# A change to a kernel

A Trainium2 kernel in raw Bass for eight cores. Each change is traced through the code before it is run; then its result is given, and at the end why.

## The inputs

From the reference program:

~~~python
kernel_name = 'mk_cond_resid_d2_seqx_r8_51d876'
~~~

The reference program's inputs, by name, type and shape, before any split over the cores:

~~~text
x: float32 [8, 128, 256]
cond_2048: float32 [8, 256]
L0_cond_Wq: float32 [128, 128]
L0_cond_Wo: float32 [128, 128]
L1_cond_ada_w: float32 [256, 1536]
L1_cond_ada_b: float32 [1536]
L1_cond_qkv_w: float32 [256, 6144]
L1_cond_qkv_b: float32 [6144]
L1_cond_out_w: float32 [2048, 256]
L1_cond_out_b: float32 [256]
L1_cond_ffn_w1: float32 [256, 1024]
L1_cond_ffn_b1: float32 [1024]
L1_cond_ffn_w2: float32 [1024, 256]
L1_cond_ffn_b2: float32 [256]
~~~

## The kernel

This version passes the check below.

~~~python
from contextlib import ExitStack
import concourse.bass as bass
from concourse import mybir
F32 = mybir.dt.float32
F32R = mybir.dt.float32r
ALU = mybir.AluOpType
ACT = mybir.ActivationFunctionType
AX = mybir.AxisListType
P = 128
CORES = 8
T = 256
D = 128
NH0, DK = 8, 16
NH1, DH = 16, 128
DIM, INNER, MLP = T, NH1 * DH, 4 * T
KT = DIM // P
NEG = 1e30
LN_EPS = 1e-6
HEAD_ROWS = 32
MASK_ROW = DK
MAX_ROW = DK + 1
TILES = 2
TILE_HEADS = NH0 // TILES
HALF_SCALE1 = float(DH) ** -0.25
ROW = 32
ROWS = P // ROW
PAIRS = NH1 // 2
HPG = 4
GROUPS = NH1 // HPG
MB = MLP // P
AT = 4
V_STEPS = (0, 3, 5)
V_RAW, V_RING = 3, 2
SPLIT_MB = MB - 2
FIRST_BUSY, LN_BUSY = 6, (3, 3)
X_IN, W_REP, ROLES = 0, T, T + TILES * P
FRONT = ROLES + 3
MASK, TEMB, ADA_B, QKV_B, B1 = 0, T, T + 2, T + 14, T + 62
TABLE = T + 70
def row_roles():
    import numpy as np
    t = np.zeros((P, 3), np.float32)
    for j in range(TILE_HEADS):
        o = j * HEAD_ROWS
        t[o:o + DK, 0] = DK ** -0.5
        t[o + MASK_ROW] = NEG, -NEG, 1.0
        t[o + MAX_ROW, 1] = 1.0
    return t
def build_program(nc, front, table, rows, wo_t, ada_w, w_qk, w_v, w_out, w_1, w_2, out):
    ctx = ExitStack()
    with ctx:
        def sb(name, shape, dt=F32):
            return ctx.enter_context(nc.sbuf_tensor(name, shape, dt))
        semaphores = {}
        def s(name):
            if name not in semaphores:
                semaphores[name] = ctx.enter_context(nc.semaphore("s_" + name))
            return semaphores[name]
        head = sb("head", [P, FRONT])
        x_in = head[:, X_IN:X_IN + T]
        w_rep = head[:, W_REP:ROLES].rearrange("p (g n) -> p g n", g=TILES)
        w_q = head[:, W_REP:ROLES].rearrange("p (h r) -> p h r", r=HEAD_ROWS)[:, :, 0:DK]
        role = head[:, ROLES:ROLES + 3]
        tab = sb("tab", [P, TABLE])
        mask_bc = tab[:, MASK:MASK + T]
        row_b = sb("row_b", [P, 2, P])
        temb = tab[:, TEMB:TEMB + KT]
        qkv_b = tab[:, QKV_B:QKV_B + 3 * NH1]
        ident = sb("ident", [P, P])
        ada = sb("ada", [P, 3, KT, 2 * DIM])
        temb_wide = sb("temb_wide", [P, KT, ROW])
        mod_rows = sb("mod_rows", [P, 2, P])
        gate_rows = sb("gate_rows", [P, 2, P])
        mod = sb("mod", [P, 8])
        mod_b = sb("mod_b", [P, 8])
        gate_bc = sb("gate_bc", [P, 2, DIM])
        epsilon = sb("epsilon", [P, 1])
        stats = sb("stats", [P, 2, 6])
        moments = sb("moments", [P, 2, 2])
        deviation = sb("deviation", [P, 2])
        rstd = sb("rstd", [P, 2])
        w_o = sb("w_o", [P, 2, 2, P])
        ones_c = sb("ones_c", [P, 2, 32])
        ones = nc.const_aps.tensor(1.0, [P, P], F32)
        left = sb("left", [P, TILES, T])
        right = sb("right", [P, TILES, T])
        left_max = sb("left_max", [P, TILES, T])
        max_cols = sb("max_cols", [P, TILES, 2, P])
        v_cols = sb("v_cols", [P, 2, NH0, 2, 32])
        inv_sum0 = sb("inv_sum0", [P, 2, P])
        context0 = sb("context0", [P, 2, P])
        xm = sb("xm", [P, DIM])
        exp0 = sb("exp0", [P, NH0, 2, T])
        w1 = exp0[:, 0:4, :, :].rearrange("p h k t -> p (h k t)").rearrange("p (k n) -> p k n", k=KT)
        w2 = exp0[:, 4:8, :, :].rearrange("p h k t -> p (h k t)").rearrange("p (m n) -> p m n", m=MB)
        wqk = sb("wqk", [P, PAIRS, KT, 4, DH])
        wv = sb("wv", [P, V_RAW, KT, HPG * DH])
        wv_h = sb("wv_h", [P, V_RING, KT, HPG * DH], F32R)
        wv_l = sb("wv_l", [P, V_RING, KT, HPG * DH], F32R)
        wo = sb("wo", [P, GROUPS, HPG, DIM])
        x1_h = sb("x1_h", [P, KT, D], F32R)
        x1_l = sb("x1_l", [P, KT, D], F32R)
        w2_h = sb("w2_h", [P, MB, DIM], F32R)
        w2_l = sb("w2_l", [P, MB, DIM], F32R)
        qk = sb("qk", [P, 2, 4, D])
        v_sb = sb("v_sb", [P, 2, HPG * DH])
        nmax1 = sb("nmax1", [P, 2, 2])
        qk_b = sb("qk_b", [P, 2 * NH1])
        sum1 = sb("sum1", [P, 2, 2])
        inv1 = sb("inv1", [P, 2, 2])
        x2 = sb("x2", [P, DIM])
        warm = sb("warm", [P, 4])
        xn = sb("xn", [P, DIM])
        x1 = sb("x1", [P, KT, D])
        x2_t = sb("x2_t", [P, KT, D])
        result = sb("result", [P, DIM])
        prob = sb("prob", [P, 2, 2, D])
        prob_t = sb("prob_t", [P, 2, 2 * D])
        at = sb("at", [P, AT, 2, D])
        x_gate = sb("x_gate", [P, DIM])
        x_base = sb("x_base", [P, DIM])
        hidden = sb("hidden", [P, MB, D])
        hidden_h = sb("hidden_h", [P, MB, D], F32R)
        hidden_l = sb("hidden_l", [P, MB, D], F32R)
        psum = ctx.enter_context(nc.psum_tensor("psum", [P, 8, 512], F32))
        banks = [psum[:, i, :] for i in range(8)]
        bank_z, bank_values, bank_warm = banks[4:6], banks[6], banks[7]
        bank_out0, bank_sums, bank_context = banks[0], (banks[1], banks[3]), (banks[2], banks[4])
        bank_rows, bank_mod, bank_gates = (banks[6], banks[3], banks[6]), (banks[6], banks[5]), [banks[i] for i in (3, 5, 7, 2)]
        bank_x1 = (banks[4], banks[1])
        bank_qk = (banks[6], banks[1])
        bank_v = banks[2]
        bank_s = banks[3:5]
        bank_t, bank_o = (banks[5], banks[6]), banks[7]
        bank_a = [banks[0]] * (PAIRS - 2) + [banks[1], banks[2]]
        bank_x2 = banks[3:5]
        bank_h = [banks[i] for i in (6, 1, 2, 5)]
        bank_f = banks[0]
        def three(pe, dst, ah, al, bh, bl, start, stop):
            pe.matmul(dst, al, bh, start=start, stop=False)
            pe.matmul(dst, ah, bl, start=False, stop=False)
            return pe.matmul(dst, ah, bh, start=False, stop=stop)
        def ln_moments(dve, l, src, ready, count):
            dve.wait_ge(ready, count)
            dve.bn_stats(stats[:, l, :], src).then_inc(s(f"ln_sums{l}"), 1)
            dve.wait_ge(s(f"ln_sums{l}"), 1)
            dve.bn_aggr(moments[:, l, :], stats[:, l, :]).then_inc(s(f"ln_moments{l}"), 1)
        def ln_deviation(act, l):
            if l == 0:
                act.wait_ge(s("epsilon"), 1)
            act.wait_ge(s(f"ln_moments{l}"), 1)
            act.activation(deviation[:, l:l + 1], moments[:, l, 1:2], ACT.Sqrt, bias=epsilon[:, :]).then_inc(s(f"ln_deviation{l}"), 1)
        def ln_normal(dve, l, src):
            dve.wait_ge(s(f"ln_deviation{l}"), 1)
            dve.reciprocal(rstd[:, l:l + 1], deviation[:, l:l + 1]).then_inc(s(f"ln_rstd{l}"), 1)
            dve.wait_ge(s(f"ln_rstd{l}"), 1)
            for k in range(KT):
                half = slice(k * P, (k + 1) * P)
                dve.tensor_scalar(xn[:, half], src[:, half], moments[:, l, 0:1], rstd[:, l:l + 1],
                                  ALU.subtract, ALU.mult).then_inc(s(f"ln_normal{l}"), 1)
        def ln_turn(pe, l, bank):
            for k in range(KT):
                pe.wait_ge(s(f"ln_normal{l}"), k + 1)
                pe.transpose(bank[k][:, 0:P], xn[:, k * P:(k + 1) * P], ident[:, :]).then_inc(s(f"ln_turned{l}"), 1)
        def ln_modulate_act(act, l, k, bank, dst):
            act.wait_ge(s("modulation"), l + 1)
            act.wait_ge(s(f"ln_turned{l}"), k + 1)
            act.activation(dst[:, k, :], bank[k][:, 0:P], ACT.Identity, bias=mod[:, 4 * l + k:4 * l + k + 1],
                           scale=mod[:, 4 * l + 2 + k:4 * l + 3 + k]).then_inc(s(f"ln_modulated{l}_{k}"), 1)
        def ln_modulate_dve(dve, l, k, bank, dst):
            dve.wait_ge(s("modulation"), l + 1)
            dve.wait_ge(s(f"ln_turned{l}"), k + 1)
            dve.tensor_scalar(dst[:, k, :], bank[k][:, 0:P], mod[:, 4 * l + 2 + k:4 * l + 3 + k], mod[:, 4 * l + k:4 * l + k + 1],
                              ALU.mult, ALU.add).then_inc(s(f"ln_modulated{l}_{k}"), 1)
        blk = ctx.enter_context(nc.Block())
        @blk.sync
        def _(sp):
            def load_ada(part):
                sp.dma_start(ada[:, part, :, :].rearrange("p k n -> p (k n)"), ada_w[part]).then_inc(s(f"ld_ada{part}"), 16)
            def load_qk(p):
                sp.dma_start(wqk[:, p, :, :, :].rearrange("p k w n -> p (k w n)"), w_qk[p])\
                  .then_inc(s(f"ld_qk{p}"), 16)
            def load_chunk(what, g):
                if what == "v" and g >= V_RAW:
                    sp.wait_ge(s("wv_split"), 2 * (g - V_RAW + 1))
                dst = (wv[:, g % V_RAW, :, :] if what == "v" else wo[:, g, :, :]).rearrange("p a n -> p (a n)")
                sp.dma_start(dst, (w_v if what == "v" else w_out)[g]).then_inc(s(f"ld_{what}{g}"), 16)
            sp.dma_start(head[:, :], front).then_inc(s("ld_front"), 16)
            sp.dma_start(tab[:, :], table).then_inc(s("ld_table"), 16)
            sp.wait_ge(s("ld_front"), 16)
            load_ada(0)
            sp.dma_start(w_o[:, :, :, :], wo_t).then_inc(s("ld_w_o"), 16)
            load_qk(0)
            load_ada(1)
            load_qk(1)
            load_chunk("v", 0)
            sp.dma_start(row_b[:, :, :].rearrange("p a n -> p (a n)"), rows).then_inc(s("ld_rows"), 16)
            load_chunk("o", 0)
            load_qk(2)
            load_chunk("v", 1)
            load_qk(3)
            load_chunk("o", 1)
            load_qk(4)
            load_chunk("v", 2)
            load_ada(2)
            sp.wait_ge(s("weighed"), 2)
            sp.wait_ge(s("qk_biased"), 2)
            sp.dma_start(w2.rearrange("p m n -> p (m n)"), w_2).then_inc(s("ld_w2"), 16)
            sp.wait_ge(s("qk_biased"), 3)
            load_qk(5)
            load_chunk("o", 2)
            sp.wait_ge(s("qk_biased"), 4)
            load_qk(6)
            load_chunk("v", 3)
            sp.wait_ge(s("qk_biased"), 5)
            load_qk(7)
            load_chunk("o", 3)
            sp.wait_ge(s("qk_biased"), 6)
            sp.dma_start(w1.rearrange("p k n -> p (k n)"), w_1).then_inc(s("ld_w1"), 16)
            sp.wait_ge(s("result"), 1)
            sp.dma_start(out, result[:, :]).then_inc(s("stored"), 16)
            sp.wait_ge(s("stored"), 16)
        @blk.gpsimd
        def _(pool):
            pool.memset(ident[:, :], 0.0).then_inc(s("zeroed"), 1)
            pool.memset(ones_c[:, :, :], 0.0).then_inc(s("zeroed"), 1)
            pool.wait_ge(s("zeroed"), 2)
            pool.affine_select(out=ident[:, :], in_=ident[:, :], compare_op=ALU.not_equal, fill=1.0, base=0,
                               pattern=[[-1, P]], channel_multiplier=1).then_inc(s("constants"), 1)
            for a in range(2):
                pool.memset(ones_c[:, a, 16 * a:16 * a + 16], 1.0).then_inc(s("constants"), 1)
            pool.memset(max_cols[:, :, :, :], 0.0).then_inc(s("max_columns_zeroed"), 1)
            pool.memset(v_cols[:, :, :, :, :], 0.0).then_inc(s("value_columns_zeroed"), 1)
            pool.memset(epsilon[:, :], LN_EPS).then_inc(s("epsilon"), 1)
            pool.wait_ge(s("ld_table"), 16)
            for l in range(2):
                last = pool.tensor_scalar(mod_b[:, 4 * l:4 * l + 4], tab[:, ADA_B + 6 * l:ADA_B + 6 * l + 4], 1.0, 0.0,
                                          ALU.mult, ALU.add)
            last.then_inc(s("mod_b_copied"), 1)
            pool.wait_ge(s("mod_b_copied"), 1)
            scales = mod_b[:, :].rearrange("p (l i) -> p l i", l=2)[:, :, 2:4]
            pool.tensor_scalar(scales, scales, 1.0, None, ALU.add).then_inc(s("mod_b"), 1)
            pool.tensor_scalar(temb_wide[:, :, :], temb[:, :].unsqueeze(2).to_broadcast([P, KT, ROW]), 1.0, None, ALU.mult)\
                .then_inc(s("temb_wide"), 1)
            pool.tensor_scalar(qk_b[:, :].rearrange("p (h w) -> p w h", w=2),
                               qkv_b[:, 0:2 * NH1].rearrange("p (w h) -> p w h", w=2), HALF_SCALE1, None, ALU.mult)                .then_inc(s("qk_bias"), 1)
            pool.wait_ge(s("rows_read"), 2)
            pool.tensor_tensor(gate_rows[:, 1, :], gate_rows[:, 0, :], row_b[:, 1, :], ALU.mult).then_inc(s("gate_bias_rows"), 1)
            def wv_low(g):
                for k in range(KT):
                    pool.wait_ge(s("wv_high"), 2 * g + k + 1)
                    pool.tensor_tensor(wv_l[:, g % V_RING, k, :], wv[:, g % V_RAW, k, :], wv_h[:, g % V_RING, k, :].bitcast(F32), ALU.subtract)\
                        .then_inc(s("wv_split"), 1)
            def gate_wo(g):
                pool.wait_ge(s(f"ld_o{g}"), 16)
                for i in range(2):
                    two = slice(2 * i, 2 * i + 2)
                    pool.tensor_tensor(wo[:, g, two, :], wo[:, g, two, :],
                                       gate_bc[:, 0, :].unsqueeze(1).to_broadcast([P, 2, DIM]), ALU.mult)\
                        .then_inc(s("weights_gated"), 1)
            def gate_w2(i):
                two = slice(2 * i, 2 * i + 2)
                pool.tensor_tensor(w2[:, two, :], w2[:, two, :], gate_bc[:, 1, :].unsqueeze(1).to_broadcast([P, 2, DIM]),
                                   ALU.mult).then_inc(s("w2_gated"), 1)
            wv_low(0)
            pool.wait_ge(s("gates"), ROWS)
            gate_wo(0)
            wv_low(1)
            gate_wo(1)
            wv_low(2)
            pool.wait_ge(s("ld_w2"), 16)
            for i in range(MB // 2):
                gate_w2(i)
            gate_wo(2)
            wv_low(3)
            gate_wo(3)
            for i in range(SPLIT_MB // 2):
                two = slice(2 * i, 2 * i + 2)
                pool.wait_ge(s("w2_high"), i + 1)
                pool.tensor_tensor(w2_l[:, two, :], w2[:, two, :], w2_h[:, two, :].bitcast(F32), ALU.subtract)\
                    .then_inc(s("w2_split"), 1)
            pool.wait_ge(s("ln_modulated1_0"), 1)
            pool.tensor_tensor(x_base[:, :], x_base[:, :], x2[:, :], ALU.add).then_inc(s("x_base"), 1)
        @blk.tensor
        def _(pe):
            def keep_busy(n, bank):
                for _ in range(n):
                    pe.matmul(bank[:, 0:P], ones, ones, start=True, stop=True)
            def queries(g):
                if g == 0:
                    pe.wait_ge(s("ld_front"), 16)
                pe.matmul(bank_z[g][:, 0:T], w_rep[:, g, :], x_in[:, :], start=True, stop=True).then_inc(s("queries"), 1)
            def values():
                for k in range(2):
                    mm = pe.matmul(bank_values[:, k * P:(k + 1) * P], x_in[:, k * P:(k + 1) * P], w_q,
                                   start=True, stop=True)
                mm.then_inc(s("values"), 1)
            def scores_qk(g):
                pe.wait_ge(s("right"), g + 1)
                for k in range(2):
                    for j in range(TILE_HEADS):
                        o = HEAD_ROWS * j
                        if g == 1 and k == 0 and j == 2:
                            pe.wait_ge(s("value_columns"), 1)
                        mm = pe.matmul(banks[TILE_HEADS * g + j][:, k * T:(k + 1) * T],
                                       left[o:o + MAX_ROW, g, k * P:(k + 1) * P], right[o:o + MAX_ROW, g, :],
                                       start=True, stop=True)
                        if k == 1:
                            mm.then_inc(s("scores_q"), 1)
            def max_rows(g):
                pe.wait_ge(s("row_max"), TILE_HEADS * (g + 1))
                if g == 0:
                    pe.wait_ge(s("constants"), 3)
                for k in range(2):
                    mm = pe.transpose(banks[TILE_HEADS * g][:, k * P:(k + 1) * P], max_cols[:, g, k, :], ident[:, :])
                mm.then_inc(s("max_rows"), 1)
            def scores_kq(g):
                pe.wait_ge(s("left_with_max"), g + 1)
                for k in range(2):
                    for j in range(TILE_HEADS):
                        o = HEAD_ROWS * j
                        mm = pe.matmul(banks[TILE_HEADS * g + j][:, k * T:(k + 1) * T],
                                       right[o:o + MAX_ROW + 1, g, k * P:(k + 1) * P],
                                       left_max[o:o + MAX_ROW + 1, g, :], start=True, stop=True)
                        if k == 1:
                            mm.then_inc(s("scores_k"), 1)
            def rows_of(part, last=True):
                if part == 0:
                    pe.wait_ge(s("temb_wide"), 1)
                pe.wait_ge(s(f"ld_ada{part}"), 16)
                for k in range(KT):
                    for j in range(ROWS):
                        mm = pe.matmul(bank_rows[part][ROW * j:ROW * (j + 1), 0:P], temb_wide[:, k, :],
                                       ada[:, part, k, j * P:(j + 1) * P], start=(k == 0), stop=(last and k == KT - 1))
                if last:
                    mm.then_inc(s("rows"), 1)
            def gate_rows_of():
                rows_of(1, last=False)
                pe.wait_ge(s("ld_rows"), 16)
                for j in range(ROWS):
                    mm = pe.matmul(bank_rows[1][ROW * j:ROW * (j + 1), 0:P], ones[ROW * j:ROW * j + 1, 0:ROW],
                                   row_b[ROW * j:ROW * j + 1, 0, :], start=False, stop=True)
                mm.then_inc(s("rows"), 1)
            def turn_modulation(l):
                pe.wait_ge(s("rows_read"), 1 if l == 0 else 3)
                pe.transpose(bank_mod[l][:, 0:P], mod_rows[:, l, :], ident[:, :]).then_inc(s("modulation_turned"), 1)
            def spread():
                pe.wait_ge(s("rows_read"), 2)
                pe.wait_ge(s("gate_bias_rows"), 1)
                for a in range(2):
                    for j in range(ROWS):
                        mm = pe.matmul(bank_gates[j][:, a * P:(a + 1) * P], ones[ROW * j:ROW * j + 1, :],
                                       gate_rows[ROW * j:ROW * j + 1, a, :], start=True, stop=True)
                mm.then_inc(s("spread"), 1)
            def weigh(bank, a, k, columns):
                for half in range(2):
                    for j in range(4):
                        h = 4 * a + j
                        mm = pe.matmul(bank[32 * j:32 * j + 32, 0:P], columns(k, h, half),
                                       exp0[:, h, k, half * P:(half + 1) * P],
                                       start=(k == 0 and half == 0), stop=(k == 1 and half == 1))
                return mm
            def sums(a):
                for k in range(2):
                    pe.wait_ge(s("exps"), TILE_HEADS if a == 0 else TILE_HEADS + k + 1)
                    mm = weigh(bank_sums[a], a, k, lambda k, h, half: ones_c[:, half, :])
                mm.then_inc(s("summed"), 1)
            def context(a):
                for k in range(2):
                    mm = weigh(bank_context[a], a, k, lambda k, h, half: v_cols[:, k, h, half, :])
                mm.then_inc(s("weighed"), 1)
            def add_input():
                pe.wait_ge(s("exps"), 1)
                pe.matmul(bank_out0[:, 0:T], ident[:, :], x_in[:, :], start=True, stop=False)
            def project(a):
                pe.wait_ge(s("normalised"), a + 1)
                if a == 0:
                    pe.wait_ge(s("ld_w_o"), 16)
                for half in range(2):
                    mm = pe.matmul(bank_out0[:, half * P:(half + 1) * P], w_o[:, a, half, :], context0[:, a, :],
                                   start=False, stop=(a == 1 and half == 1))
                mm.then_inc(s("projected"), 1)
            def busy_after(h, bank):
                pe.wait_ge(s("row_max"), h)
                keep_busy(2, bank)
            keep_busy(FIRST_BUSY, bank_warm)
            for g in range(TILES):
                queries(g)
            values()
            keep_busy(1, bank_warm)
            scores_qk(0)
            scores_qk(1)
            for h in range(TILE_HEADS - 1):
                busy_after(h + 1, banks[h])
            max_rows(0)
            keep_busy(2, banks[1])
            scores_kq(0)
            busy_after(TILE_HEADS + 2, banks[TILE_HEADS + 1])
            max_rows(1)
            add_input()
            scores_kq(1)
            sums(0)
            context(0)
            sums(1)
            context(1)
            project(0)
            project(1)
            rows_of(0)
            gate_rows_of()
            turn_modulation(0)
            pe.wait_ge(s("modulation"), 1)
            ln_turn(pe, 0, bank_x1)
            spread()
            def project_qk(p):
                pe.wait_ge(s(f"ld_qk{p}"), 16)
                if p >= 2:
                    pe.wait_ge(s("qk_biased"), p - 1)
                for w in range(4):
                    for k in range(KT):
                        mm = pe.matmul(bank_qk[p % 2][:, w * D:(w + 1) * D], wqk[:, p, k, w, :], x1[:, k, :],
                                       start=(k == 0), stop=(k == KT - 1))
                mm.then_inc(s("qk_products"), 1)
            def project_first_qk():
                pe.wait_ge(s("ld_qk0"), 16)
                for k in range(KT):
                    pe.wait_ge(s(f"ln_modulated0_{k}"), 1)
                    for w in range(4):
                        mm = pe.matmul(bank_qk[0][:, w * D:(w + 1) * D], wqk[:, 0, k, w, :], x1[:, k, :],
                                       start=(k == 0 and w == 0), stop=(k == KT - 1 and w == 3))
                mm.then_inc(s("qk_products"), 1)
            def project_v(g):
                if g:
                    pe.wait_ge(s("v_read"), g)
                pe.wait_ge(s("wv_split"), 2 * (g + 1))
                if g == 0:
                    pe.wait_ge(s("x1_split"), 1)
                    pe.wait_ge(s("residuals"), ROWS)
                for k in range(KT):
                    mm = three(pe, bank_v[:, :], x1_h[:, k, :], x1_l[:, k, :], wv_h[:, g % V_RING, k, :],
                               wv_l[:, g % V_RING, k, :], k == 0, k == KT - 1)
                mm.then_inc(s("v_products"), 1)
            def scores(p):
                if p >= 2:
                    pe.wait_ge(s("exps1"), p - 1)
                pe.wait_ge(s("qk_biased"), p + 1)
                if p == 0:
                    pe.wait_ge(s("residuals"), ROWS)
                for a in range(2):
                    mm = pe.matmul(bank_s[p % 2][:, a * D:(a + 1) * D], qk[:, p % 2, 2 * a, :], qk[:, p % 2, 2 * a + 1, :],
                                   start=True, stop=True)
                mm.then_inc(s("scores"), 1)
            def turn(p):
                pe.wait_ge(s("probs"), p + 1)
                if 1 <= p < PAIRS - 1:
                    pe.wait_ge(s("probs_t"), p)
                for a in range(2):
                    mm = pe.transpose(bank_t[p // (PAIRS - 1)][:, a * D:(a + 1) * D], prob[:, p % 2, a, :], ident[:, :])
                mm.then_inc(s("probs_turned"), 1)
            def attend(p):
                pe.wait_ge(s("probs_t"), p + 1)
                pe.wait_ge(s("v_read"), p // 2 + 1)
                if p == 0:
                    pe.wait_ge(s("layer0_kept"), 1)
                if 0 < p < PAIRS - 2:
                    pe.wait_ge(s("attention"), p)
                for a in range(2):
                    j = 2 * (p % 2) + a
                    mm = pe.matmul(bank_a[p][:, a * D:(a + 1) * D], v_sb[:, (p // 2) % 2, j * DH:(j + 1) * DH],
                                   prob_t[:, p % 2, a * D:(a + 1) * D], start=True, stop=True)
                mm.then_inc(s("attended"), 1)
            def out_project(p):
                pe.wait_ge(s("attention"), p + 1)
                pe.wait_ge(s("weights_gated"), p + 1)
                for a in range(2):
                    mm = pe.matmul(bank_o[:, 0:DIM], at[:, p % AT, a, :], wo[:, p // 2, 2 * (p % 2) + a, :],
                                   start=(p == 0 and a == 0), stop=(p == PAIRS - 1 and a == 1))
                mm.then_inc(s("out_products"), 1)
            project_first_qk()
            project_qk(1)
            scores(0)
            project_v(0)
            scores(1)
            for p in range(PAIRS - 2):
                project_qk(p + 2)
                turn(p)
                if p in V_STEPS:
                    project_v(1 + V_STEPS.index(p))
                else:
                    out_project(p - 1 - sum(v < p for v in V_STEPS[1:]))
                attend(p)
                scores(p + 2)
            turn(PAIRS - 2)
            out_project(PAIRS - 5)
            attend(PAIRS - 2)
            out_project(PAIRS - 4)
            turn(PAIRS - 1)
            out_project(PAIRS - 3)
            attend(PAIRS - 1)
            out_project(PAIRS - 2)
            out_project(PAIRS - 1)
            rows_of(2)
            turn_modulation(1)
            keep_busy(LN_BUSY[0], bank_h[1])
            ln_turn(pe, 1, bank_x2)
            keep_busy(LN_BUSY[1], bank_h[1])
            def first_ffn_in():
                pe.wait_ge(s("ld_w1"), 16)
                for k in range(KT):
                    pe.wait_ge(s(f"ln_modulated1_{k}"), 1)
                    for m in range(2):
                        mm = pe.matmul(bank_h[m][:, 0:D], w1[:, k, m * P:(m + 1) * P], x2_t[:, k, :],
                                       start=(k == 0), stop=(k == KT - 1))
                        if k == KT - 1:
                            mm.then_inc(s("hidden_products"), 1)
            def ffn_in(m):
                if m >= len(bank_h):
                    pe.wait_ge(s("hidden"), m - len(bank_h) + 1)
                for k in range(KT):
                    mm = pe.matmul(bank_h[m % len(bank_h)][:, 0:D], w1[:, k, m * P:(m + 1) * P], x2_t[:, k, :],
                                   start=(k == 0), stop=(k == KT - 1))
                mm.then_inc(s("hidden_products"), 1)
            def ffn_out(m):
                start, stop = m == 0, m == MB - 1
                if m < SPLIT_MB:
                    pe.wait_ge(s("w2_split"), m // 2 + 1)
                    pe.wait_ge(s("hidden_low"), m + 1)
                    three(pe, bank_f[:, 0:DIM], hidden_h[:, m, :], hidden_l[:, m, :], w2_h[:, m, :], w2_l[:, m, :],
                          start, stop)
                else:
                    pe.wait_ge(s("w2_gated"), m // 2 + 1)
                    pe.wait_ge(s("hidden"), m + 1)
                    mm = pe.matmul(bank_f[:, 0:DIM], hidden[:, m, :], w2[:, m, :], start=start, stop=stop)
                if m == MB - 1:
                    mm.then_inc(s("ffn_products"), 1)
            first_ffn_in()
            ffn_in(2)
            for m in range(MB):
                if m + 3 < MB:
                    ffn_in(m + 3)
                ffn_out(m)
        @blk.scalar
        def _(act):
            act.activation(warm[:, 0:1], ones[:, 0:1], ACT.Exp)
            for g in range(TILES):
                act.wait_ge(s("left"), g + 1)
                act.activation(right[:, g, :], left[:, g, :], ACT.Identity, bias=role[:, 1:2], scale=role[:, 0:1])\
                   .then_inc(s("right"), 1)
            def exponentials(h):
                act.wait_ge(s("scores_k"), h + 1)
                act.activation(exp0[:, h, :, :].rearrange("p k t -> p (k t)"), banks[h][:, :], ACT.Exp)\
                   .then_inc(s("exps"), 1)
            def value_columns():
                act.wait_ge(s("values"), 1)
                act.wait_ge(s("value_columns_zeroed"), 1)
                v = bank_values[:, 0:2 * P].rearrange("p (k h e) -> p k h e", k=2, h=NH0)
                for half in range(2):
                    for k in range(2):
                        last = act.activation(v_cols[:, k, :, half, 16 * half:16 * half + 16], v[:, k, :, :], ACT.Copy)
                last.then_inc(s("value_columns"), 1)
            value_columns()
            for h in range(TILE_HEADS):
                exponentials(h)
            for k in range(2):
                act.wait_ge(s("scores_k"), NH0)
                act.activation(exp0[:, TILE_HEADS:NH0, k, :], psum[:, TILE_HEADS:NH0, k * T:(k + 1) * T], ACT.Exp)\
                   .then_inc(s("exps"), 1)
            def read_rows(part, dst):
                act.wait_ge(s("rows"), part + 1)
                act.activation(dst, bank_rows[part][:, 0:P], ACT.Copy).then_inc(s("rows_read"), 1)
            act.activation(warm[:, 2:3], ones[:, 0:1], ACT.Sqrt)
            for k in range(KT):
                act.wait_ge(s("ld_v0"), 16)
                act.activation(wv_h[:, 0, k, :], wv[:, 0, k, :], ACT.Copy).then_inc(s("wv_high"), 1)
            ln_deviation(act, 0)
            read_rows(0, mod_rows[:, 0, :])
            read_rows(1, gate_rows[:, 0, :])
            ln_modulate_act(act, 0, 0, bank_x1, x1)
            act.wait_ge(s("ln_normal0"), KT)
            act.activation(xm[:, :], bank_out0[:, 0:T], ACT.Copy).then_inc(s("layer0_kept"), 1)
            act.wait_ge(s("spread"), 1)
            for j in range(ROWS):
                act.activation(gate_bc[:, j // 2, j % 2 * P:(j % 2 + 1) * P], bank_gates[j][:, 0:P], ACT.Copy)\
                   .then_inc(s("gates"), 1)
            act.activation(warm[:, 0:1], ones[:, 0:1], ACT.Exp)
            def softmax_exp(p):
                act.wait_ge(s("row_max1"), p + 1)
                if p >= 2:
                    act.wait_ge(s("probs_turned"), p - 1)
                    act.wait_ge(s("inverse_sums1"), p - 1)
                for a in range(2):
                    last = act.activation(prob[:, p % 2, a, :], bank_s[p % 2][:, a * D:(a + 1) * D], ACT.Exp,
                                          bias=nmax1[:, p % 2, a:a + 1], scale=1.0, accum_out=sum1[:, p % 2, a:a + 1])
                last.then_inc(s("exps1"), 1)
            def softmax_scale(p):
                act.wait_ge(s("inverse_sums1"), p + 1)
                for a in range(2):
                    last = act.activation(prob[:, p % 2, a, :], prob[:, p % 2, a, :], ACT.Copy, scale=inv1[:, p % 2, a:a + 1])
                last.then_inc(s("probs"), 1)
            def wv_high(g, k):
                act.wait_ge(s(f"ld_v{g}"), 16)
                if g >= V_RING:
                    act.wait_ge(s("v_products"), g - V_RING + 1)
                act.activation(wv_h[:, g % V_RING, k, :], wv[:, g % V_RAW, k, :], ACT.Copy).then_inc(s("wv_high"), 1)
            def w2_high(i):
                act.wait_ge(s("w2_gated"), i + 1)
                act.activation(w2_h[:, 2 * i:2 * i + 2, :], w2[:, 2 * i:2 * i + 2, :], ACT.Copy).then_inc(s("w2_high"), 1)
            def values_out(g):
                act.wait_ge(s("v_products"), g + 1)
                if g >= 2:
                    act.wait_ge(s("attended"), 2 * (g - 1))
                act.activation(v_sb[:, g % 2, :], bank_v[:, :], ACT.Copy).then_inc(s("v_read"), 1)
            def probs_out(p):
                act.wait_ge(s("probs_turned"), p + 1)
                if p >= 2:
                    act.wait_ge(s("attended"), p - 1)
                act.activation(prob_t[:, p % 2, :], bank_t[p // (PAIRS - 1)][:, 0:2 * D], ACT.Copy).then_inc(s("probs_t"), 1)
            wv_high(1, 0)
            wv_high(1, 1)
            softmax_exp(0)
            softmax_scale(0)
            values_out(0)
            softmax_exp(1)
            softmax_scale(1)
            for p in range(PAIRS - 2):
                probs_out(p)
                if p in V_STEPS:
                    values_out(1 + V_STEPS.index(p))
                if p in (0, 4):
                    for k in range(KT):
                        wv_high(2 + p // 4, k)
                if p == 2:
                    w2_high(0)
                    w2_high(1)
                if p == 3:
                    w2_high(2)
                if p == PAIRS - 3:
                    probs_out(PAIRS - 2)
                softmax_exp(p + 2)
                softmax_scale(p + 2)
            probs_out(PAIRS - 1)
            act.activation(warm[:, 3:4], ones[:, 0:1], ACT.Sqrt)
            read_rows(2, mod_rows[:, 1, :])
            ln_deviation(act, 1)
            act.activation(warm[:, 1:2], nmax1[:, 0, 0:1], ACT.Gelu)
            ln_modulate_act(act, 1, 1, bank_x2, x2_t)
            for m in range(MB):
                act.wait_ge(s("hidden_products"), m + 1)
                act.activation(hidden[:, m, :], bank_h[m % len(bank_h)][:, 0:D], ACT.Gelu,
                               bias=tab[:, B1 + m:B1 + m + 1], scale=1.0).then_inc(s("hidden"), 1)
        @blk.vector
        def _(dve):
            def left_operand(g):
                dve.wait_ge(s("queries"), g + 1)
                dve.scalar_tensor_tensor(left[:, g, :], bank_z[g][:, 0:T], role[:, 2:3], mask_bc[:, :], ALU.add, ALU.mult)\
                   .then_inc(s("left"), 1)
            def row_max(h):
                g, j = divmod(h, TILE_HEADS)
                if h == 0:
                    dve.wait_ge(s("max_columns_zeroed"), 1)
                dve.wait_ge(s("scores_q"), h + 1)
                dve.tensor_reduce(max_cols[:, g, :, HEAD_ROWS * j + MAX_ROW],
                                  banks[h][:, :].rearrange("p (k t) -> p k t", k=2), AX.X, ALU.max, negate=True)\
                   .then_inc(s("row_max"), 1)
            def left_with_max(g):
                dve.wait_ge(s("max_rows"), g + 1)
                dve.tensor_tensor(left_max[:, g, :], banks[TILE_HEADS * g][:, 0:T], left[:, g, :], ALU.add)\
                   .then_inc(s("left_with_max"), 1)
            def divide(a):
                dve.wait_ge(s("summed"), a + 1)
                dve.reciprocal(inv_sum0[:, a, :], bank_sums[a][:, 0:P]).then_inc(s("inverse_sums"), 1)
                dve.wait_ge(s("inverse_sums"), a + 1)
                dve.wait_ge(s("weighed"), a + 1)
                dve.tensor_tensor(context0[:, a, :], bank_context[a][:, 0:P], inv_sum0[:, a, :], ALU.mult)\
                   .then_inc(s("normalised"), 1)
            def modulation(l):
                dve.wait_ge(s("modulation_turned"), l + 1)
                if l == 0:
                    dve.wait_ge(s("mod_b"), 1)
                dve.tensor_tensor(mod[:, 4 * l:4 * l + 4], bank_mod[l][:, 0:P].rearrange("p (j r) -> p j r", j=ROWS)[:, :, 0],
                                  mod_b[:, 4 * l:4 * l + 4], ALU.add).then_inc(s("modulation"), 1)
            dve.wait_ge(s("ld_table"), 16)
            for g in range(TILES):
                left_operand(g)
            for h in range(TILE_HEADS + 1):
                row_max(h)
            left_with_max(0)
            for h in range(TILE_HEADS + 1, NH0):
                row_max(h)
            left_with_max(1)
            divide(0)
            divide(1)
            ln_moments(dve, 0, bank_out0[:, 0:T], s("projected"), 2)
            ln_normal(dve, 0, bank_out0)
            modulation(0)
            ln_modulate_dve(dve, 0, 1, bank_x1, x1)
            def qk_biased(p):
                dve.wait_ge(s("qk_products"), p + 1)
                if p >= 2:
                    dve.wait_ge(s("scores"), p - 1)
                if p == 0:
                    dve.wait_ge(s("qk_bias"), 1)
                dve.scalar_tensor_tensor(qk[:, p % 2, :, :], bank_qk[p % 2][:, :].rearrange("p (w n) -> p w n", w=4), HALF_SCALE1,
                                         qk_b[:, 4 * p:4 * p + 4].unsqueeze(2).to_broadcast([P, 4, D]), ALU.mult, ALU.add)                   .then_inc(s("qk_biased"), 1)
            def softmax_max(p):
                dve.wait_ge(s("scores"), p + 1)
                if p >= 2:
                    dve.wait_ge(s("exps1"), p - 1)
                dve.tensor_reduce(nmax1[:, p % 2, :], bank_s[p % 2][:, 0:2 * D].rearrange("p (a t) -> p a t", a=2),
                                  AX.X, ALU.max, negate=True).then_inc(s("row_max1"), 1)
            def softmax_divide(p):
                dve.wait_ge(s("exps1"), p + 1)
                if p >= 2:
                    dve.wait_ge(s("probs"), p - 1)
                dve.reciprocal(inv1[:, p % 2, :], sum1[:, p % 2, :]).then_inc(s("inverse_sums1"), 1)
            def attention_biased(p):
                dve.wait_ge(s("attended"), p + 1)
                if p >= AT:
                    dve.wait_ge(s("out_products"), p - AT + 1)
                dve.tensor_tensor(at[:, p % AT, :, :], bank_a[p][:, 0:2 * D].rearrange("p (a n) -> p a n", a=2),
                                  qkv_b[:, 2 * NH1 + 2 * p:2 * NH1 + 2 * p + 2].unsqueeze(2).to_broadcast([P, 2, D]),
                                  ALU.add).then_inc(s("attention"), 1)
            def residuals():
                dve.wait_ge(s("layer0_kept"), 1)
                for j in range(ROWS):
                    half = slice(j % 2 * P, (j % 2 + 1) * P)
                    dve.wait_ge(s("gates"), j + 1)
                    dve.tensor_tensor((x_gate if j < 2 else x_base)[:, half], bank_gates[j][:, P:2 * P], xm[:, half], ALU.add)\
                       .then_inc(s("residuals"), 1)
            dve.wait_ge(s("ln_modulated0_0"), 1)
            dve.wait_ge(s("ln_modulated0_1"), 1)
            dve.tensor_copy(x1_h[:, :, :], x1[:, :, :]).then_inc(s("x1_high"), 1)
            dve.wait_ge(s("x1_high"), 1)
            dve.tensor_tensor(x1_l[:, :, :], x1[:, :, :], x1_h[:, :, :].bitcast(F32), ALU.subtract).then_inc(s("x1_split"), 1)
            qk_biased(0)
            residuals()
            qk_biased(1)
            softmax_max(0)
            softmax_divide(0)
            softmax_max(1)
            softmax_divide(1)
            qk_biased(2)
            for p in range(PAIRS - 2):
                if p:
                    qk_biased(p + 2)
                softmax_max(p + 2)
                attention_biased(p)
                softmax_divide(p + 2)
            attention_biased(PAIRS - 2)
            attention_biased(PAIRS - 1)
            dve.wait_ge(s("out_products"), PAIRS)
            dve.tensor_tensor(x2[:, :], bank_o[:, 0:DIM], x_gate[:, :], ALU.add).then_inc(s("attention_out"), 1)
            ln_moments(dve, 1, x2[:, :], s("attention_out"), 1)
            modulation(1)
            ln_normal(dve, 1, x2)
            ln_modulate_dve(dve, 1, 0, bank_x2, x2_t)
            for m in range(SPLIT_MB):
                dve.wait_ge(s("hidden"), m + 1)
                dve.tensor_copy(hidden_h[:, m, :], hidden[:, m, :]).then_inc(s("hidden_high"), 1)
                dve.wait_ge(s("hidden_high"), m + 1)
                dve.tensor_tensor(hidden_l[:, m, :], hidden[:, m, :], hidden_h[:, m, :].bitcast(F32), ALU.subtract)\
                   .then_inc(s("hidden_low"), 1)
            dve.wait_ge(s("ffn_products"), 1)
            dve.wait_ge(s("x_base"), 1)
            dve.tensor_tensor(result[:, :], bank_f[:, 0:DIM], x_base[:, :], ALU.add).then_inc(s("result"), 1)
def lay_out(inputs):
    import numpy as np
    c = np.ascontiguousarray
    i = {k: np.asarray(v) for k, v in inputs.items()}
    wq_t = i["L0_cond_Wq"].T
    rep = np.zeros((P, NH0, HEAD_ROWS), np.float32)
    rep[:, :, 0:DK] = wq_t.reshape(P, NH0, DK)
    wo_t = np.zeros((4, 2, DK, 2, 2, D), np.float32)
    for half in range(2):
        wo_t[:, half, :, :, half, :] = i["L0_cond_Wo"].T.reshape(2, 4, DK, D).transpose(1, 2, 0, 3)
    ada_w = i["L1_cond_ada_w"].reshape(KT, P, 6, DIM)[:, :, [0, 1, 2, 5, 3, 4]].reshape(KT, P, 3, 2 * DIM).transpose(2, 1, 0, 3)
    ada_w = ada_w.reshape(3, P, KT * 2 * DIM)
    qkv = i["L1_cond_qkv_w"].reshape(KT, P, 3, NH1, DH)
    w_qk = qkv[:, :, 0:2].reshape(KT, P, 2, PAIRS, 2, DH).transpose(3, 1, 0, 4, 2, 5).reshape(PAIRS, P, KT * 4 * DH)
    w_v = qkv[:, :, 2].reshape(KT, P, GROUPS, HPG * DH).transpose(2, 1, 0, 3).reshape(GROUPS, P, KT * HPG * DH)
    w_out = i["L1_cond_out_w"].reshape(GROUPS, HPG, DH, DIM).transpose(0, 2, 1, 3).reshape(GROUPS, P, HPG * DIM)
    shared = {
        "wo_t": wo_t.reshape(P, 2, 2, D),
        "ada_w": c(ada_w),
        "w_qk": c(w_qk), "w_v": c(w_v), "w_out": c(w_out),
        "w_1": c(i["L1_cond_ffn_w1"].reshape(KT, P, MLP).transpose(1, 0, 2).reshape(P, KT * MLP)),
        "w_2": c(i["L1_cond_ffn_w2"].reshape(MB, P, DIM).transpose(1, 0, 2).reshape(P, MB * DIM)),
        "rows": c(np.repeat(np.concatenate([i["L1_cond_ada_b"][2 * DIM:3 * DIM], i["L1_cond_ada_b"][5 * DIM:6 * DIM],
                                            i["L1_cond_out_b"], i["L1_cond_ffn_b2"]])
                            .reshape(2, ROWS, P).transpose(1, 0, 2).reshape(ROWS, 2 * P), ROW, axis=0)),
    }
    cores = []
    for b in range(CORES):
        front = np.concatenate([i["x"][b], rep.reshape(P, TILES * P), row_roles()], axis=1)
        table = np.concatenate([
            np.broadcast_to(i["cond_2048"][b], (P, T)), i["cond_2048"][b].reshape(KT, P).T,
            i["L1_cond_ada_b"].reshape(12, P).T, i["L1_cond_qkv_b"].reshape(3 * NH1, DH).T,
            i["L1_cond_ffn_b1"].reshape(MB, P).T], axis=1)
        cores.append({"front": c(front), "table": c(table), **shared})
    return cores
def kernel(**inputs):
    import numpy as np
    import concourse.bacc as bacc
    from concourse.bass_utils import run_bass_kernel_spmd
    nc = bacc.Bacc("TRN2", target_bir_lowering=False, num_devices=CORES)
    cores = lay_out(inputs)
    aps = {n: nc.dram_tensor(n + "_dram", a.shape, mybir.dt.from_np(a.dtype), kind="ExternalInput").ap()
           for n, a in cores[0].items()}
    aps["out"] = nc.dram_tensor("out_dram", (D, DIM), F32, kind="ExternalOutput").ap()
    build_program(nc, **aps)
    result = run_bass_kernel_spmd(nc, [{n + "_dram": a for n, a in core.items()} for core in cores],
                                  core_ids=list(range(CORES)))
    return np.stack([result.results[b]["out_dram"] for b in range(CORES)])
~~~

## The check

Each version is built for the chip and then run in the instruction-level simulator with its race detector on. The run must end, and the outputs must be finite and agree with the reference within bounds. A version can fail by a data race, a semaphore race, a deadlock, NaN or inf, wrong values, a read of memory that it has not written, or a refusal by the build. The simulator fills memory that was never written with NaN and refuses most reads of bytes that still belong to an earlier tile. The race detector takes semaphore waits and drains, with what follows from them, as order. Queue order serves between TensorE's matmuls and transposes, except in the row-tile case below; on another engine it does not order a compute instruction's write after an earlier compute instruction's read, whatever the distance. It also counts as data races, when nothing orders them, two engines on one PSUM bank and 32-partition quadrant, reads included; two matmuls from different row tiles of one tiling mode into one bank and quadrant; and two Pool instructions in which different Q7 cores both read or both write the same 16 partitions, the cores being counted from each operand's start partition. A wait on an engine's compute instruction covers its earlier compute instructions. Most reads of SBUF or PSUM bytes last written under another tensor's name are refused, padding included.

## Change 1, to the kernel above

~~~diff
--- before.py
+++ after.py
@@ -124,7 +124,7 @@
         hidden_l = sb("hidden_l", [P, MB, D], F32R)
         psum = ctx.enter_context(nc.psum_tensor("psum", [P, 8, 512], F32))
         banks = [psum[:, i, :] for i in range(8)]
-        bank_z, bank_values, bank_warm = banks[4:6], banks[6], banks[7]
+        bank_z, bank_values, bank_warm = banks[4:6], banks[1], banks[7]
         bank_out0, bank_sums, bank_context = banks[0], (banks[1], banks[3]), (banks[2], banks[4])
         bank_rows, bank_mod, bank_gates = (banks[6], banks[3], banks[6]), (banks[6], banks[5]), [banks[i] for i in (3, 5, 7, 2)]
         bank_x1 = (banks[4], banks[1])
@@ -291,6 +291,7 @@
                     pe.wait_ge(s("ld_front"), 16)
                 pe.matmul(bank_z[g][:, 0:T], w_rep[:, g, :], x_in[:, :], start=True, stop=True).then_inc(s("queries"), 1)
             def values():
+                pe.wait_ge(s("row_max"), 2)
                 for k in range(2):
                     mm = pe.matmul(bank_values[:, k * P:(k + 1) * P], x_in[:, k * P:(k + 1) * P], w_q,
                                    start=True, stop=True)
@@ -300,8 +301,6 @@
                 for k in range(2):
                     for j in range(TILE_HEADS):
                         o = HEAD_ROWS * j
-                        if g == 1 and k == 0 and j == 2:
-                            pe.wait_ge(s("value_columns"), 1)
                         mm = pe.matmul(banks[TILE_HEADS * g + j][:, k * T:(k + 1) * T],
                                        left[o:o + MAX_ROW, g, k * P:(k + 1) * P], right[o:o + MAX_ROW, g, :],
                                        start=True, stop=True)
@@ -316,6 +315,8 @@
                 mm.then_inc(s("max_rows"), 1)
             def scores_kq(g):
                 pe.wait_ge(s("left_with_max"), g + 1)
+                if g == 0:
+                    pe.wait_ge(s("value_columns"), 1)
                 for k in range(2):
                     for j in range(TILE_HEADS):
                         o = HEAD_ROWS * j
@@ -386,12 +387,11 @@
             keep_busy(FIRST_BUSY, bank_warm)
             for g in range(TILES):
                 queries(g)
-            values()
-            keep_busy(1, bank_warm)
             scores_qk(0)
             scores_qk(1)
-            for h in range(TILE_HEADS - 1):
-                busy_after(h + 1, banks[h])
+            busy_after(1, banks[0])
+            values()
+            busy_after(3, banks[2])
             max_rows(0)
             keep_busy(2, banks[1])
             scores_kq(0)
~~~

### Trace

1. The diff in order.
 - `bank_values` moves from `banks[6]` to `banks[1]`.
 - `values()` gains `pe.wait_ge(s("row_max"), 2)`.
 - `scores_qk` loses the `value_columns` wait at g=1, k=0, j=2 (bank 6).
 - `scores_kq(0)` gains a `value_columns` >= 1 wait.
 - On the PE queue, `values()` moves behind `scores_qk(1)`. One `keep_busy(1, bank_warm)` goes, and the three `busy_after` calls become `busy_after(1, banks[0])`, `values()`, `busy_after(3, banks[2])`.

2. Could the new wait deadlock? `values()` needs `row_max` 2, which needs `scores_q` 2. The PE raises that in `scores_qk(0)`, which needs `right` 1, and `scores_qk(1)` needs `right` 2. ScalarE issues both `right` activations before `value_columns()`, which is where it waits for `values`. The Vector queue runs `left_operand(0)`, `left_operand(1)`, `row_max(0)` and onward without waiting for `value_columns`. `scores_kq(0)` waits for `value_columns`, which needs only `values` and `value_columns_zeroed`. No cycle appears.

3. Does `values()` overwrite scores still needed in bank 1? The scores of head 1 go to `banks[1]` columns 0:512, and `row_max(1)` reads them. `row_max` is incremented once per head in order, so value 2 means the reads of heads 0 and 1 are done. The first matmul writes columns 0:128 and the second 128:256, both with `start=True`. No later instruction reads the old head-1 scores, since `max_rows(0)` writes `banks[0]` and `left_with_max(0)` reads `banks[0]`.

4. Does bank 6 lose protection through the removed wait? With g=1, j=2 the write goes to `banks[6]`. Previously ScalarE read the values there; now nothing uses bank 6 before that write. `bank_z` is banks 4 and 5, whose Vector reads precede `left`, then `right` 2, which `scores_qk(1)` awaits. The removal is consistent with the move.

5. Row tiles: in bank 1 the head-1 scores use rows 32 to 48 and `values()` uses all 128 rows. `row_max` 2 follows `scores_q` 2, so those score matmuls have completed before `values()` starts.

6. The reader of the new bank is `value_columns()` on ScalarE. It takes `v = bank_values[:, 0:2 * P]`, that is `banks[1]` columns 0:256, through four activations, with `value_columns` incremented on the last. Which PE writes to bank 1 come after `values()`? In queue order: `busy_after(3, banks[2])` writes bank 2; `max_rows(0)` writes bank 0; `keep_busy(2, banks[1])` writes bank 1 columns 0:128; then `scores_kq(0)` writes banks 0 to 3.

7. `scores_kq(0)` is closed by its new first-trip wait on `value_columns` >= 1. Is the `keep_busy(2, banks[1])` in front of it also closed? Its body is only `pe.matmul(bank[:, 0:P], ones, ones, start=True, stop=True)`, with no wait. The PE waits passed since `values()` are `row_max` >= 3 from `busy_after(3, ...)`, `row_max` >= 4 from `max_rows(0)`, and `constants` >= 3 there.

8. Does any of these imply that ScalarE has finished reading? `row_max` 4 comes from Vector reductions of heads 2 and 3, which wait on `scores_q` and, once, `max_columns_zeroed`. `constants` comes from Pool, before its `value_columns_zeroed` memset. Neither chain contains ScalarE's `value_columns` increment. The only such wait is in `scores_kq(0)`, after the two filler matmuls. Nothing orders the filler writes behind the reads.

9. What overlaps: the filler covers columns 0:128 on all 128 partitions. The k=0 activations, for both halves, read exactly those columns, and the k=1 activations read columns 128:256 of the same bank in all four quadrants. The Trainium skill's PSUM page says a TensorE write and a ScalarE read in one bank and quadrant collide, even at disjoint columns, and asks for a semaphore guard by bank. Had the filler landed early, head values would become 128, the product of two all-ones operands over 128 rows. ScalarE may well finish while Vector reduces heads 2 and 3, so values could survive on a given timing; the missing order remains.

10. Remaining places. `busy_after(1, banks[0])` follows `row_max` 1, so bank 0 was read. `busy_after(3, banks[2])` follows `row_max` 3. `context(0)` reads `v_cols` after `sums(0)` waits for `exps` 4, and `exps` are issued behind `value_columns` on ScalarE, with the explicit PE wait too. `sums(0)` into bank 1 waits for all four exponentials. The operands are otherwise unchanged in kind, and no space is added.

11. Ranking: the unordered filler write in bank 1 against ScalarE's reads of the values is present on every schedule. Wrong values are only a possible consequence of timing. The forecast is a data race at `keep_busy(2, banks[1])`.

Verdict before the run: it fails with a data race (chance of passing: 4 in 100).

### Result

The version failed with a data race.

~~~text
PsumBankConflict: PSUM bank conflict (core 0): Activation READ(psum) and the earlier PE WRITE(psum) both use PSUM bank 1, partitions 0-31, and nothing orders them: the earlier instruction is PE instruction #34 and engine Activation is only synchronized with PE instructions through #28.
Prior Instruction I-195 :  PE Matmult out=[dt.float32@psum_set+512:[[4096, 128], [1, 128]]] in=[dt.float32@const-float32-1.0_set:[[1, 128], [0, 128]], dt.float32@const-float32-1.0_set:[[1, 128], [0, 128]]] start_tensor_calc=True stop_tensor_calc=True tile_size=(128, 128) tile_position=(0, 0) 
Current Instruction I-672 : ACT Activation wait:S[s_value_columns_zeroed]>=1 out=[dt.float32@v_cols_set:[[1024, 128], [64, 8], [1, 16]]] in=[dt.float32@psum_set+512:[[4096, 128], [1, 128]], 0, 1, 0] func=ActivationFunctionType.Copy 
~~~

## Trying a fix

Steps 6 to 9 found it. PE instruction #34, I-195 at `psum_set+512`, is the second filler of `keep_busy(2, banks[1])`; #28 ends `values()`, the last PE work that I-672 on Activation has waited for. The filler needs a bank already read: bank 2, after `row_max` 4.

~~~diff
--- before.py
+++ after.py
@@ -394,5 +394,5 @@
             busy_after(3, banks[2])
             max_rows(0)
-            keep_busy(2, banks[1])
+            keep_busy(2, banks[2])
             scores_kq(0)
             busy_after(TILE_HEADS + 2, banks[TILE_HEADS + 1])
~~~

`max_rows(0)` waits for `row_max` 4, so the Vector read of head 2 in bank 2 is over, and ScalarE reads that bank only after `scores_kq(0)`. Bank 1 then stays untouched until the `value_columns` wait. The filler's successor in bank 2 is a score matmul with `start=True`, as it was in bank 1. No count, wait or space changes; the remaining risk is a second fault hidden by the first. Chance of passing: 94 in 100.

The patched version passed the check.

The pass confirms that moving the filler to bank 2 removes the race and that the new order of `values()` holds under the check; the patched version was not run on a chip. The patch cures the fault: it adds no wait, so `max_rows(0)` and the fillers may still overlap ScalarE's reads of the values. It gives up no part of the change, and the code shows no other place to mend.

## Why change 1 failed

The rule is the one on the Trainium skill's PSUM page: guard PSUM by bank and quadrant, for every PE write, fillers included. Before the change the values lay in bank 6, and `row_max` 4 covered head 1's read of bank 1. A chip is exposed too (not run): a filler that overlaps the reads raises an error and mostly gives wrong data, and one that lands first leaves 128 in columns 0:128.

The trace in hindsight. The forecast of a data race was right. Steps 7 and 8 decided it, by listing the PE waits passed since `values()` ahead of `keep_busy(2, banks[1])` and finding none that comes from ScalarE; both hold. The timing doubt in step 9 does not matter to the check, which reports the missing order. The patched version differs from the failing one only in the filler's bank, and its pass supports the closures in steps 2 to 5 and 10 as far as the check goes.

To carry over. When a buffer moves to another PSUM bank, list every later PE write to that bank, filler matmuls included, and check that a wait from which the reader's completion follows, directly or through other waits, stands before the first of them that touches a quadrant being read.
